# A change to a kernel

A Trainium2 kernel in raw Bass. Each change is traced through the code before it is run; then its result is given, and at the end why.

## The inputs

The reference program's inputs, by name, type and shape:

~~~text
x: float32 [12500, 128]
src: int32 [412500]
dst: int32 [412500]
edge_attr_64: float32 [412500, 64]
L0_gnn_W_in: float32 [128, 128]
L0_gnn_b_in: float32 [128]
L0_gnn_W_out: float32 [128, 128]
L0_gnn_b_out: float32 [128]
L0_gnn_w_ih: float32 [384, 256]
L0_gnn_w_hh: float32 [384, 128]
L0_gnn_b_ih: float32 [384]
L0_gnn_b_hh: float32 [384]
L1_gnn_W1: float32 [320, 128]
L1_gnn_b1: float32 [128]
L1_gnn_W2: float32 [128, 128]
L1_gnn_b2: float32 [128]
L1_gnn_Wa: float32 [64, 1]
L1_gnn_ba: float32 [1]
~~~

## The kernel

This version passes the check below. Parts that the changes do not touch are left out, as marked.

~~~python
import concourse.bass as bass
from concourse import mybir
import numpy as np
F32 = mybir.dt.float32
I32 = mybir.dt.int32
BF16 = mybir.dt.bfloat16
ALU = mybir.AluOpType
ACT = mybir.ActivationFunctionType
AXX = mybir.AxisListType.X
P = 128
N, D, E, BOND = 12500, 128, 412500, 64
NB = -(-N // P)
NPAD = NB * P
LAST = N - (NB - 1) * P
HU, HV = 13, 8
# ... lines 16 to 18 left out
assert TP * TT == E and BK >= NB
RING = 16
HALF = RING // 2
QUAD = 4
TURNS = -(-(E // P + NB) // RING)
SLOTS = TURNS * RING
assert SLOTS >= (E + NB * (P - 1)) // P
SG = 27
SCOLS = P * SG
assert SCOLS >= SLOTS + RING
# ... lines 29 to 32 left out
assert A_TURNS * RING >= (SIDE + NB * (P - 1)) // P
assert B_TURNS * RING >= (E - SIDE + 2 * NB * (P - 1)) // P
SG_S = A_TURNS * RING // P
S_COLS = 2 * P * SG_S
assert S_COLS >= S_TURNS * RING + RING
QW = 4
QUADROWS = QW * P
QPS = 5
QSTEPS = HS // HALF
QSIDE = QSTEPS // 2 * QPS
assert QSIDE >= (SIDE + NB * (QUADROWS - 1)) // QUADROWS
assert QSIDE >= (E - SIDE + NB * (P - 1) + NB * (QUADROWS - 1)) // QUADROWS
SG_Q = 5
Q_COLS = QSIDE + P * SG_Q
assert P * SG_Q >= QSIDE + QPS
MIX = 16
assert MIX >= HALF + QPS and (QSTEPS + 1) * MIX <= S_COLS
HC, CG = 110, 5
HSTEPS = TT // HC
assert HSTEPS * HC == TT and HSTEPS % 2 == 0 and HC % CG == 0 and CG * HU <= P
# ... lines 53 to 59 left out
SRC_NONE, DST_NONE = NB * P, 16000
COPIES = 5
PACKET = 11
STRIPES = 4
# ... lines 64 to 73 stand in the diff
GROUPS_D, B_GROUP, PLANES = SG * P // HALF, HS // HALF, 7
SRC_HI, SRC_LO, GATHER, LOCAL, BUCKET, SRC, DST = range(PLANES)
TRIO = 3
assert SG % TRIO == 0 and TRIO * P <= 512
GRPS = 4
DEEP = GRPS * HALF
LOOK = 2 * GRPS
assert B_GROUP % LOOK == 0 and SLOTS % (2 * DEEP) == 0
class Chain:
    def __init__(self, engine, sem):
        self.engine, self.sem, self.base, self.turn, self.per, self.n = engine, sem, 0, 0, 0, 0
    def loop(self, turn, per):
        self.turn, self.per, self.n = turn, per, 0
    def end(self, turns):
        assert self.n == self.per, (self.n, self.per)
        self.base += turns * self.per
        self.turn, self.per, self.n = 0, 0, 0
# ... lines 91 to 98 left out
    def wait(self, mark=None):
        if self.per == 0:
            self.engine.wait_ge(self.sem, self.base if mark is None else mark)
        else:
            mark = self.n if mark is None else mark
            self.engine.wait_ge(self.sem, self.turn * self.per + (self.base + mark))
# ... lines 105 to 107 left out
class Core:
    def __init__(self, nc, ins, out):
        self.nc, self.ins, self.out = nc, ins, out
# ... lines 111 to 119 left out
        self.before = sb("before", [P, P], BF16)
        self.after = sb("after", [P, P], BF16)
        self.ident_b = sb("ident_b", [P, P], BF16)
        self.ones = sb("ones", [P, P], BF16)
        self.ones_f = sb("ones_f", [P, P])
        self.zeros_b = sb("zeros_b", [P, 2], BF16)
        self.iota_b = sb("iota_b", [P, P], BF16)
# ... lines 127 to 132 stand in the diff
        self.tab = sb("tab", [P, S_COLS], I32)
        self.blk_s = sb("blk_s", [P, S_COLS], BF16)
        self.run = sb("run", [P, 2 * (NB + 1)])
        self.small = sb("small", [P, 512])
        self.flag = sb("flag", [1, 2], I32)
        self.w = sb("w", [P, 4 * D + 3 * 3 * D + 3 * D])
        self.rows = sb("rows", [1, 3 * D + 3 * D + D])
        self.b2 = sb("b2", [P, D])
        self.ba = sb("ba", [P, 1])
        self.sum_out = self.p3_flat[:, 0:(NB + 1) * (D + 1)].rearrange("p (b d) -> p b d", d=D + 1)
        self.spare = self.p3_flat[:, (NB + 1) * (D + 1):(NB + 1) * XW]
        self.bank = [nc.alloc_psum_tensor(f"bank{n}", [P, 512], F32) for n in range(8)]
        self.iota_p = self.bank[7][:, 0:P]
        def dram(name, shape, dt=F32):
            return nc.dram_tensor(name, shape, dt).ap()
# ... lines 148 to 150 left out
        self.x_pad = dram("x_padded", [NPAD, D])
# ... lines 152 to 163 left out
        self.s_xpad = nc.alloc_semaphore("x_padded_out")
        self.s_w = nc.alloc_semaphore("weights_in")
        self.s_acc0 = nc.alloc_semaphore("sums_zeroed")
    def part(self, first, words):
        return self.ring[:, first:first + words]
    def sem(self, name):
        self.stage_sems.append(self.nc.alloc_semaphore(name))
        return self.stage_sems[-1]
    def sems(self, name, n):
        return [self.sem(f"{name}{k}") for k in range(n)]
# ... lines 174 to 179 left out
def load_constants_and_count(c):
    nc, ins = c.nc, c.ins
    s_const, s_ids, s_edge = c.sem("const_in"), c.sems("ids_in", 2), c.sem("shift_in")
# ... lines 183 to 187 left out
    scratch = c.p3_flat[0:TP, :]
    raw = scratch[:, 0:2 * (TT + 1)].bitcast(I32).rearrange("p (k t) -> p k t", k=2)
    pairs = c.pairs()
    after = scratch[:, 7000:7000 + TT // 2].bitcast(BF16)
# ... lines 192 to 205 left out
    with nc.Block() as block:
        @block.sync
        def _(sp):
            ids = [ins[name].rearrange("(p t) -> p t", p=TP) for name in ("src", "dst")]
            for k in (1, 0):
                for rows in (slice(0, WHOLE), slice(WHOLE, TP)):
                    sp.dma_start(raw[rows, k, 0:TT], ids[k][rows, :]).then_inc(s_ids[k], 16)
# ... lines 213 to 219 left out
            for rows in (slice(0, WHOLE), slice(WHOLE, TP)):
                sp.dma_start(together[rows, :], pairs[rows, :, :].rearrange("p t k -> p (t k)")).then_inc(s_out, 16)
# ... lines 222 to 225 left out
        def _(act):
            act.dma_start(c.consts[:, :], ins["consts"]).then_inc(s_const, 16)
            for n, name, width, part in ((W_IN, "W_in", D, P), (W_OUT, "W_out", D, P), (W_IH1, "w_ih1", 3 * D, P),
                                         (W_IH2, "w_ih2", 3 * D, P), (W_HH, "w_hh", 3 * D, P), (W_1A, "W1a", D, P),
                                         (W_1B, "W1b", D, P), (W_2, "W2", D, P), (W_1C, "W1c", D, BOND)):
                act.dma_start(c.weight(n, width, part), ins[name]).then_inc(c.s_w, 16)
            act.dma_start(c.w[0:BOND, W_A * D:W_A * D + 1], ins["Wa"]).then_inc(c.s_w, 16)
            for n, name, width in ((B_IH, "b_ih", 3 * D), (B_HH, "b_hh", 3 * D), (B_1, "b1", D)):
                act.dma_start(c.rows[0:1, n * D:n * D + width], ins[name]).then_inc(c.s_w, 16)
            act.dma_start(c.b2[:, :], ins["b2"].to_broadcast([P, D])).then_inc(c.s_w, 16)
            act.dma_start(c.ba[:, :], ins["ba"].to_broadcast([P, 1])).then_inc(c.s_w, 16)
# ... lines 237 to 241 left out
            act.dma_start(c.x_pad[N:NPAD, :], blank_x[0:NPAD - N, :]).then_inc(s_out, 16)
            for k in (1, 0):
                act.wait_ge(s_ids[k], 32)
                nc.scalar.copy(pairs[:, :, k], raw[:, k, 0:TT]).then_inc(s_pk, 1)
# ... lines 246 to 256 left out
        def _(dve):
# ... lines 258 to 268 left out
            with dve.Fori(0, HSTEPS // 2) as i:
# ... lines 270 to 294 left out
        def _(pe):
# ... lines 296 to 299 left out
            with pe.Fori(0, HSTEPS // 2) as i:
                for n in range(2):
                    pe.wait_ge(s_dig, 4 * i + 2 * n + 2)
                    for t in range(0, HC, CG):
                        last = nc.tensor.matmul(cross, us[n][:, t:t + CG, :].rearrange("p t d -> p (t d)"),
                                                vs[n][:, t:t + CG, :].rearrange("p t d -> p (t d)"),
                                                start=False, stop=False)
                    last.then_inc(s_cnt, 1)
# ... lines 308 to 310 left out
            for t in range(CG):
                last = nc.tensor.matmul(counts, c.ident[0:CG * HU, t * HU:(t + 1) * HU],
                                        cross_s[:, t * HV:(t + 1) * HV], start=(t == 0), stop=(t == CG - 1))
            last.then_inc(s_cntd, 1)
            pe.wait_ge(s_viol, 1)
            nc.tensor.matmul(c.bank[2][0:1, 0:1], viol, c.ones_f[0:TP, 0:1], start=True, stop=True).then_inc(s_flag, 1)
def make_slot_tables(c, jobs, label, scratch):
    nc = c.nc
    part = lambda first, words: scratch[:, first:first + words]
# ... lines 320 to 326 left out
    with nc.Block() as block:
# ... lines 328 to 342 left out
        def _(dve):
            step = Chain(dve, s_step)
            step.link(nc.vector.memset(zero, 0.0))
            for k, (row, slotno, tables, col, limit, shift_by) in enumerate(jobs):
# ... lines 347 to 349 left out
                starts, blocks = part(576, sg).bitcast(I32), part(640, sg).bitcast(I32)
# ... lines 351 to 366 left out
                nc.vector.tensor_scalar(blocks, past, float(NB), None, ALU.min).then_inc(s_made, 1)
                nc.vector.tensor_scalar(nodes, past, float(NB), float(P), ALU.min, ALU.mult).then_inc(s_made, 1)
                step.link(nc.vector.tensor_tensor_scan(tiles, cnt, zero, 0.0, ALU.add, ALU.add))
                nc.vector.tensor_tensor(rest, tiles, cnt, ALU.subtract).then_inc(s_made, 1)
# ... lines 371 to 377 left out
S_STARTS, S_BLOCKS, D_STARTS, D_BLOCKS = 0, 32, 64, 96
def sort_by_dst(c):
# ... lines 380 to 382 left out
    s_sc, s_bsc = c.sems("sort_scattered", PT), c.sems("sort_bonds_scattered", PT)
# ... lines 384 to 394 left out
    run = c.run[0:TP, 0:NB]
    TU = TT // PT
    with nc.Block() as block:
# ... lines 398 to 425 left out
        def _(pe):
            unsorted = nc.tensor.value_load(c.flag[0:1, 0:1], min_val=0, max_val=E)
            with pe.If(unsorted > 0):
                with pe.Fori(0, TU) as i:
# ... lines 430 to 435 left out
        def _(pool):
            unsorted = nc.gpsimd.value_load(c.flag[0:1, 0:1], min_val=0, max_val=E)
            with pool.If(unsorted > 0):
                with pool.Fori(0, TU) as i:
# ... lines 440 to 461 left out
def list_ids_by_slot(c):
    nc = c.nc
    s_tab, s_raw, s_cast, s_turned = c.sem("l_tables"), c.sems("l_raw_in", 2), c.sem("l_cast"), c.sem("l_turned")
    s_dst, s_step, s_made, s_out = c.sem("l_dst_copied"), c.sem("l_steps"), c.sem("l_made"), c.sems("l_out", 2)
    STEPS, W = SG // TRIO, TRIO * P
    area = lambda first, words: c.p3_flat[:, first:first + words]
    starts = area(0, SG).bitcast(I32)
    blocks = area(64, SCOLS // 2).bitcast(BF16)
    raw = [area(2048 + n * 2 * W, 2 * W).bitcast(I32) for n in range(2)]
    ids = [area(4096 + n * 2 * W, 2 * W).rearrange("p (s k e) -> p s k e", s=TRIO, k=2) for n in range(2)]
    late, whole = area(5888, W).rearrange("p (g k) -> p g k", k=HALF), area(6400, W).bitcast(I32).rearrange("p (g k) -> p g k", k=HALF)
# ... lines 473 to 476 left out
    with nc.Block() as block:
        @block.sync
        def _(sp):
            with nc.allow_non_contiguous_dma(reason="one start per partition"):
                sp.dma_start(starts, c.d_tables[0].rearrange("o (s p) -> p (o s)", p=P)).then_inc(s_tab, 16)
            sp.dma_start(blocks, c.d_tables[2].to_broadcast([P, SCOLS])).then_inc(s_tab, 16)
# ... lines 483 to 500 left out
        def _(dve):
# ... lines 502 to 509 left out
            for t in range(STEPS):
# ... lines 511 to 518 left out
                step.link(nc.vector.tensor_tensor(plane(LOCAL), plane(DST), grouped(blocks[:, t * W:(t + 1) * W]), ALU.subtract))
# ... lines 520 to 522 left out
                nc.vector.tensor_scalar(plane(GATHER).bitcast(I32), plane(SRC), float(N - 1), None, ALU.min).then_inc(s_made, 1)
# ... lines 524 to 529 left out
        def _(pe):
            for t in range(STEPS):
# ... lines 532 to 534 left out
                for j in range(TRIO):
                    for k in range(2):
                        last = nc.tensor.transpose(turned[k][t % 2][:, j * P:(j + 1) * P], ids[t % 2][:, j, k, :], c.ident)
                last.then_inc(s_turned, 1)
        @block.scalar
        def _(act):
            for t in range(STEPS):
# ... lines 542 to 544 left out
                nc.scalar.copy(lists[t % 2][:, :, DST, :], grouped(turned[1][t % 2])).then_inc(s_dst, 1)
def sum_in_first(c):
    nc = c.nc
    s_tab, s_ready, s_zero, s_go = c.sem("p_tables"), c.sem("p_iota"), c.sem("p_zeroed"), c.sem("p_go")
    s_ids, s_g = c.sems("p_ids_in", LOOK), c.sems("p_gathered", DEEP)
# ... lines 550 to 556 stand in the diff
    top = DEEP * W
    hot = [c.part(top + n * HALF * P, HALF * P).rearrange("p (k b) -> p k b", k=HALF) for n in range(2)]
    top += 2 * HALF * P
    ids = [c.part(top + n * 6 * HALF, 6 * HALF).rearrange("p (f k) -> p f k", k=HALF) for n in range(LOOK)]
    top += LOOK * 6 * HALF
    his = [c.part(top + n * HALF * HU, HALF * HU).bitcast(BF16).rearrange("p (s k d) -> p s k d", s=2, k=HALF) for n in range(2)]
    top += 2 * HALF * HU
    los = [c.part(top + n * HALF * HV, HALF * HV).bitcast(BF16).rearrange("p (s k d) -> p s k d", s=2, k=HALF) for n in range(2)]
    top += 2 * HALF * HV
    cross_s = [c.part(top + s * HALF * HV, HALF * HV)[0:HALF * HU, :] for s in range(2)]
# ... lines 567 to 575 stand in the diff
        @block.sync
        def _(sp):
            def load_ids(u, g):
                sp.dma_start(ids[g][:, 0:4, :].rearrange("p f k -> p (f k)"), c.slots_d[:, bass.ds(u, 1), 0:4 * HALF]
# ... lines 580 to 586 left out
            with sp.Fori(0, TURNS_P) as i:
# ... lines 588 to 590 left out
            for g in range(LOOK):
                sp.wait_ge(s_ids[g], 32 * TURNS_P + 32)
# ... lines 593 to 595 left out
                sp.dma_start(c.cnt_dram[1 + s:2 + s, :].rearrange("o (u v) -> (o u) v", u=HU),
                             totals[:, s * HV:(s + 1) * HV]).then_inc(s_out, 16)
            sp.wait_ge(s_out, 32)
        @block.vector
# ... lines 600 to 606 stand in the diff
                u = i * LOOK + (LOOK * ahead + g)
                dve.wait_ge(s_ids[g], 32 * i + (32 * ahead + 32))
                local = ids[g][:, LOCAL, :]
                nc.vector.tensor_tensor(hot[g % 2], local.unsqueeze(2).to_broadcast([P, HALF, P]),
                                        c.iota_p.unsqueeze(1).to_broadcast([P, HALF, P]), ALU.is_equal).then_inc(s_hot, 1)
                dve.wait_ge(s_digits_read, u + 1)
                for hot_d, plane, width in ((his[g % 2], SRC_HI, HU), (los[g % 2], SRC_LO, HV)):
                    for s in range(2):
                        digit = ids[g][:, plane + 4 * s, :].bitcast(I32)
# ... lines 616 to 634 stand in the diff
                        if k % 2 == 0:
                            dve.wait_ge(s_agg, u * PAIRS + (GRPS * PAIRS + r + 1))
                        to = c.acc[:, bass.ds(blocks[k], 1), :].rearrange("p o d -> p (o d)")
                        dve.wait_ge(s_acc, u * HALF + (k + 2 * BANKS))
# ... lines 639 to 649 stand in the diff
                nc.vector.tensor_copy(cross_s[s], cross[s]).then_inc(s_cross, 1)
            dve.wait_ge(s_counted, 2)
            nc.vector.tensor_copy(totals, counts).then_inc(s_cnt, 1)
# ... lines 653 to 658 stand in the diff
                rows_k = E // COPIES
                into = c.bond_d[bass.ds(aside + k * rows_k, rows_k), :]
# ... lines 661 to 685 stand in the diff
            with pool.Fori(0, TURNS_P) as i:
                for g in range(LOOK):
                    u = i * LOOK + g
                    pool.wait_ge(s_ids[g], 32 * i + 32)
                    pool.wait_ge(s_agg, u * PAIRS + PAIRS)
                    pool.sem_inc(s_go, 1)
                    for k in range(HALF):
                        at = g % GRPS * HALF + k
                        pool.indirect_dma_start(
                            out=gath[:, at, 0:D], out_offset=None, in_=c.ins["x"],
# ... lines 696 to 698 left out
        def _(pe):
# ... lines 700 to 702 left out
            pe.wait_ge(s_zero, 2)
            def count(u, g):
                pe.wait_ge(s_digits, u * 4 + 4)
                for s in range(2):
                    last = nc.tensor.matmul(cross[s], his[g % 2][:, s, :, :].rearrange("p k d -> p (k d)"),
                                            los[g % 2][:, s, :, :].rearrange("p k d -> p (k d)"),
                                            start=False, stop=False, skip_group_check=True)
                last.then_inc(s_digits_read, 1)
            def blank(start):
                for s in range(2):
                    last = nc.tensor.matmul(cross[s], c.zeros_b[:, 0:1].to_broadcast([P, HALF * HU]),
                                            c.zeros_b[:, 0:1].to_broadcast([P, HALF * HV]),
                                            start=start, stop=not start, skip_group_check=True)
                return last
            blank(True)
            with pe.Fori(0, TURNS_P) as i:
                for g in range(LOOK):
# ... lines 720 to 722 left out
                    for r in range(PAIRS):
                        pe.wait_ge(s_acc, u * HALF + (2 * r + 2))
                        for k in range(2 * r, 2 * r + 2):
                            at = g % GRPS * HALF + k
                            pe.wait_ge(s_g[at], 32 * i + 16 * (g // GRPS + 1))
                            last = nc.tensor.matmul(c.bank[r % BANKS][:, k % 2 * W:(k % 2 + 1) * W], hot[g % 2][:, k, :],
                                                    gath[:, at, :], start=True, stop=True)
                        last.then_inc(s_agg, 1)
            blank(False).then_inc(s_counted, 1)
            pe.wait_ge(s_cross, 2)
            for s in range(2):
                for t in range(HALF):
                    last = nc.tensor.matmul(counts[:, s * HV:(s + 1) * HV], c.ident[0:HALF * HU, t * HU:(t + 1) * HU],
                                            cross_s[s][:, t * HV:(t + 1) * HV], start=(t == 0), stop=(t == HALF - 1),
                                            skip_group_check=True)
            last.then_inc(s_counted, 1)
def sort_records(c):
    nc = c.nc
    s_tab, s_run, s_first, s_go = c.sem("r_tables"), c.sem("r_run_in"), c.sem("r_first"), c.sem("r_go")
    s_ids, s_bond, s_sc = c.sems("r_ids_in", GRPS), c.sems("r_bonds_in", DEEP), c.sems("r_scattered", DEEP)
    s_hot, s_t, s_tc = c.sem("r_hot"), c.sem("r_turned"), c.sem("r_turned_copied")
    s_rank, s_read, s_x, s_xv, s_pos = (c.sem("r_ranks"), c.sem("r_ranks_read"), c.sem("r_x_done"),
# ... lines 745 to 747 left out
    top = DEEP * REC
    ids = [c.part(top + n * 4 * HALF, 4 * HALF).rearrange("p (f k) -> p f k", k=HALF) for n in range(GRPS)]
    top += GRPS * 4 * HALF
    hist = [c.part(top + n * (HALF * BK1 // 2), HALF * BK1 // 2).bitcast(BF16).rearrange("p (k b) -> p k b", k=HALF)
            for n in range(2)]
    top += HALF * BK1
# ... lines 754 to 762 stand in the diff
    pos = c.small[:, 128:128 + DEEP].bitcast(I32)
    run = c.run[0:1, :].rearrange("p (s b) -> p s b", s=2)
    ranks = c.bank[0][:, 0:QUAD * BK1].rearrange("p (k b) -> p k b", k=QUAD)
    turned = [c.bank[1 + n][:, 0:QUAD * P // 2].bitcast(BF16).rearrange("p (k b) -> p k b", k=QUAD) for n in range(2)]
    found = [c.bank[3 + n][:, :].rearrange("p (k d) -> p k d", k=QUAD) for n in range(2)]
    with nc.Block() as block:
        @block.sync
        def _(sp):
# ... lines 771 to 779 left out
            sp.dma_start(c.blk_s[:, 0:Q_COLS], c.q_tables[2].to_broadcast([P, Q_COLS])).then_inc(s_tab, 16)
            def load_bonds(u, g, turn):
                starts = slot_values(c, mybir.EngineType.SP, D_STARTS, u * HALF, HALF)
                for k, start in zip(range(g * HALF, (g + 1) * HALF), starts):
                    sp.wait_ge(s_sc[k], turn)
# ... lines 785 to 791 left out
            for part in range(SPARTS):
                if part:
                    sp.wait_ge(c.s_copy[part + 1], 16)
                with sp.Fori(part * (TURNS_R // SPARTS), (part + 1) * (TURNS_R // SPARTS)) as i:
# ... lines 796 to 808 left out
        def _(dve):
# ... lines 810 to 832 left out
            with dve.Fori(0, TURNS_R) as i:
# ... lines 834 to 838 left out
        def _(pe):
            pe.sem_inc(s_xv, 4)
            pe.wait_ge(s_run, 32)
            def count(weights, j, q):
                hot_src = hist[q // 2 % 2][:, QUAD * q % HALF + j, :]
                return nc.tensor.matmul(ranks[:, j, :], weights[:, :], hot_src, start=False, stop=False,
                                        skip_group_check=True)
            def add_total(first, last, j, q):
                hot_src = hist[q // 2 % 2][:, QUAD * q % HALF + j, :]
                return nc.tensor.matmul(ranks[:, first:last, :], c.ones[:, :],
                                        hot_src.unsqueeze(1).to_broadcast([P, last - first, BK1]),
                                        start=False, stop=False, skip_group_check=True)
            def turn_hot(i, q):
                pe.wait_ge(s_hot, i * QUADS + (2 * (q // 2) + 1))
                pe.wait_ge(s_tc, i * QUADS + (q + 1))
                for j in range(QUAD):
                    last = nc.tensor.transpose(turned[q % 2][:, j, :], hot[q // 2 % 2][:, QUAD * q % HALF + j, :], c.ident_b[:, :])
                last.then_inc(s_t, 1)
            def rank(i, q):
                pe.wait_ge(s_hot, i * QUADS + (2 * (q // 2) + 2))
                for j in range(QUAD):
                    last = count(c.before, j, q)
                    if j < QUAD - 1:
                        add_total(j + 1, QUAD, j, q)
                last.then_inc(s_rank, 1)
# ... lines 864 to 867 left out
                    if j:
                        add_total(0, j, j, q)
            def find(i, q):
                blocks = slot_values(c, mybir.EngineType.PE, D_BLOCKS, i * DEEP + QUAD * q, QUAD)
# ... lines 872 to 881 stand in the diff
            for s in range(2):
                nc.tensor.matmul(ranks, c.ones_f[0:1, :], run[:, s, :].unsqueeze(1).to_broadcast([1, QUAD, BK1]),
                                 start=True, stop=False, skip_group_check=True)
                with pe.Fori(s * (TURNS_R // 2), (s + 1) * (TURNS_R // 2)) as i:
# ... lines 886 to 891 left out
        def _(act):
            def copy_hot(i, q):
                act.wait_ge(s_t, i * QUADS + (q + 1))
                nc.scalar.copy(hot_t[q % 2], turned[q % 2]).then_inc(s_tc, 1)
            copy_hot(0, 0)
            with act.Fori(0, TURNS_R) as i:
                for q in range(QUADS):
# ... lines 899 to 903 left out
                    nc.scalar.copy(rec[:, ks, IDS:IDS + 2], ids[q // 2][:, 2:4, QUAD * q % HALF:QUAD * q % HALF + QUAD]
                                   .rearrange("p j k -> p k j")).then_inc(s_xv, 1)
                    act.wait_ge(s_x, i * QUADS + (q + 1))
                    nc.scalar.copy(rec[:, ks, XS:XS + D], found[q % 2]).then_inc(s_xv, 1)
        @block.gpsimd
        def _(pool):
            pool.wait_ge(s_first, 1)
            for s in range(2):
                with pool.Fori(s * (TURNS_R // 2), (s + 1) * (TURNS_R // 2)) as i:
# ... lines 913 to 922 left out
def sum_rest(c):
    nc = c.nc
    s_zero, s_step, s_go = c.sem("s_zeroed"), c.sem("s_steps"), c.sem("s_go")
    s_ids, s_win, s_g = c.sems("s_ids_in", LOOK), c.sems("s_windows_in", 4), c.sems("s_gathered", DEEP)
# ... lines 927 to 929 left out
    PAIRS, IN_BANKS, W = HALF // 2, 2, D + 1
    GROUPS = ((0, 3), (3, QPS))
    gath = c.part(0, DEEP * W).rearrange("p (k r) -> p k r", k=DEEP)
    top = DEEP * W
# ... lines 934 to 938 left out
    assert top + LOOK * 2 * HALF <= RINGW
# ... lines 940 to 943 left out
    with nc.Block() as block:
        @block.sync
        def _(sp):
# ... lines 947 to 960 left out
            for n, edges in enumerate(c.edges):
                with sp.Fori(n * (QSTEPS // 2 // LOOK), (n + 1) * (QSTEPS // 2 // LOOK)) as i:
# ... lines 963 to 971 left out
        def _(dve):
            step = Chain(dve, s_step)
            nc.vector.memset(gath[:, :, D:W], 1.0).then_inc(s_zero, 1)
            nc.vector.memset(c.sum_out, 0.0).then_inc(s_zero, 1)
            dve.wait_ge(s_zero, 2)
# ... lines 977 to 981 left out
            def prepare_out(i, g, h, ahead=0):
# ... lines 983 to 985 left out
                step.link(nc.vector.tensor_tensor(
                    lo.rearrange("p (j k) -> p j k", k=QW), win[:, g % 2 * QPS + a:g % 2 * QPS + b, :, 0],
                    c.blk_s[:, bass.ds(i * (LOOK * QPS) + ((g + LOOK * ahead) * QPS + a), b - a)]
                    .unsqueeze(2).to_broadcast([P, b - a, QW]), ALU.subtract))
# ... lines 990 to 992 left out
            def add_in(u, r, blocks):
                dve.wait_ge(s_agg_in, u * PAIRS + (GRPS * PAIRS + r + 1))
                for k in range(2 * r, 2 * r + 2):
                    to = c.acc[:, bass.ds(blocks[k], 1), :].rearrange("p o d -> p (o d)")
# ... lines 997 to 999 left out
            def add_out(u, j, blocks):
                dve.wait_ge(s_agg_out, u * QPS + (2 * QPS + j + 1))
                to = c.sum_out[:, bass.ds(blocks[HALF + j], 1), :].rearrange("p o d -> p (o d)")
# ... lines 1003 to 1007 left out
            with dve.Fori(0, QSTEPS // LOOK) as i:
                step.loop(i, LOOK * 2)
                for g in range(LOOK):
                    u, g1, ahead = i * LOOK + g, (g + 1) % LOOK, (g + 1) // LOOK
                    prepare_in(i, g1, ahead)
                    blocks = slot_values(c, mybir.EngineType.DVE, S_BLOCKS, u * MIX, HALF + QPS)
                    add_out(u, 0, blocks)
                    add_in(u, 0, blocks)
                    add_out(u, 1, blocks)
                    add_out(u, 2, blocks)
# ... lines 1018 to 1028 left out
        def _(pool):
            pool.wait_ge(s_zero, 2)
# ... lines 1031 to 1042 left out
        def _(pe):
# ... lines 1044 to 1047 left out
            pe.wait_ge(s_zero, 2)
            def sum_out(u, g, j):
# ... lines 1050 to 1053 left out
                for k in range(QW):
                    last = nc.tensor.matmul(out_bank[j], hot_out[:, j * QW + k, :], win[:, g % 2 * QPS + j, k, 2:2 + W],
                                            start=(k == 0), stop=(k == QW - 1))
                last.then_inc(s_agg_out, 1)
            def sum_in(i, g, r):
# ... lines 1059 to 1062 left out
                for k in range(2 * r, 2 * r + 2):
                    pe.wait_ge(s_g[g % GRPS * HALF + k], 16 * (LOOK // GRPS) * i + 16 * (g // GRPS + 1))
                    last = nc.tensor.matmul(in_bank[r % IN_BANKS][:, k % 2 * W:(k % 2 + 1) * W], hot_in[:, g % 2 * HALF + k, :],
                                            gath[:, g % GRPS * HALF + k, :], start=True, stop=True)
                last.then_inc(s_agg_in, 1)
# ... lines 1068 to 1079 left out
def node_update(c):
    nc, ins = c.nc, c.ins
    s_go, s_tab = c.sem("go3"), c.sem("n_tables")
    s_in, s_step, s_t, s_tc = c.sems("n_in", XSLOTS), c.sem("n_steps"), c.sem("n_transposed"), c.sem("n_copied")
    s_zero, s_col, s_fold, s_folded = c.sem("n_zeroed"), c.sem("n_bias_in"), c.sem("n_folds"), c.sem("n_folds_copied")
    s_bias, s_biases, s_rc, s_mean = c.sem("n_bias_pieces"), c.sems("n_bias_rows", 3), c.sem("n_counts"), c.sem("n_means")
    s_gate, s_sig, s_pre, s_tanh = c.sem("n_gates"), c.sem("n_sig"), c.sem("n_pre"), c.sem("n_tanh")
    s_y, s_var, s_std, s_h, s_ht, s_htc = c.sem("n_y"), c.sem("n_var"), c.sem("n_std"), c.sem("n_h"), c.sem("n_ht"), c.sem("n_htc")
    s_pq, s_high, s_q, s_rem, s_mid, s_low = (c.sem("n_pq"), c.sem("n_p_high"), c.sem("n_q_copied"), c.sem("n_p_rest"),
                                              c.sem("n_p_mid"), c.sem("n_p_low"))
    s_hout, s_qout = c.sems("n_h_out", 2), c.sems("n_q_out", 2)
    W = D + 1
    top = [0]
    def place(words, part=P, dt=F32):
# ... lines 1094 to 1120 left out
    with nc.Block() as block:
        @block.sync
        def _(sp):
            sp.wait_ge(s_zero, 4)
            with nc.allow_non_contiguous_dma(reason="one value per partition"):
                sp.dma_start(col_in[:, 0:1], ins["b_in"]).then_inc(s_col, 16)
                sp.dma_start(col_out[:, 1:2], ins["b_out"]).then_inc(s_col, 16)
            for n in range(XSLOTS):
                sp.dma_start(xs[n], c.x_pad[n * P:(n + 1) * P, :]).then_inc(s_in[n], 16)
            sp.dma_start(c.tab[S_STARTS:S_STARTS + 1, :], c.s_tables[0]).then_inc(s_tab, 16)
            sp.dma_start(c.tab[S_BLOCKS:S_BLOCKS + 1, :], c.s_tables[1]).then_inc(s_tab, 16)
            sp.dma_start(c.blk_s[:, :], c.s_tables[2].to_broadcast([P, S_COLS])).then_inc(s_tab, 16)
# ... lines 1133 to 1137 left out
            def reload(i, j):
                b = i * TURN + j
                sp.wait_ge(s_y, b + 1)
                sp.dma_start(xs[j % XSLOTS], c.x_pad[bass.ds((b + XSLOTS) * P, P), :]).then_inc(s_in[j % XSLOTS], 16)
# ... lines 1142 to 1148 left out
        def _(dve):
            step = Chain(dve, s_step)
            nc.vector.memset(col_in, 0.0).then_inc(s_zero, 1)
            nc.vector.memset(col_out, 0.0).then_inc(s_zero, 1)
            nc.vector.memset(third, 0.0).then_inc(s_zero, 1)
            dve.wait_ge(s_zero, 3)
            nc.vector.memset(third[:, 2:3], 1.0).then_inc(s_zero, 1)
            nc.vector.memset(has, 1.0).then_inc(s_zero, 1)
            step.mark(nc.vector.tensor_scalar(rc_in, c.acc[:, :, D], 1.0, None, ALU.max))
            step.mark(nc.vector.tensor_scalar(rc_out, c.sum_out[:, :, D], 1.0, None, ALU.max))
            dve.wait_ge(s_zero, 5)
# ... lines 1160 to 1179 left out
            nc.vector.tensor_tensor(piece[0], rest, piece[1], ALU.subtract).then_inc(s_bias, 1)
            nc.vector.tensor_tensor(b1_piece[0], b1_rest, b1_piece[1], ALU.subtract).then_inc(s_bias, 1)
            def gru(i, j):
# ... lines 1183 to 1190 left out
                nc.vector.tensor_tensor(y, keep, drop, ALU.subtract).then_inc(s_y, 1)
# ... lines 1192 to 1210 left out
            def normalise(b, n, turn):
                if not isinstance(turn, int):
                    dve.wait_ge(s_hout[n], 16 * turn)
                    dve.wait_ge(s_ht, b - 1)
                nc.vector.tensor_scalar(h1[n], flat(nodes[:, bass.ds(b, 1), :]), mv[:, bass.ds(b, 1), 0],
                                        rstd[:, bass.ds(b, 1)], ALU.subtract, ALU.mult).then_inc(s_h, 1)
            def split(b, n):
                parts = flat(c.p3_b[:, bass.ds(b, 1), :])
                dve.wait_ge(s_high, b + 1)
                nc.vector.tensor_tensor(rem[n], c.bank[2 + n][:, 0:D], parts[:, 0:D], ALU.subtract).then_inc(s_rem, 1)
            def lowest(b, n):
                parts = flat(c.p3_b[:, bass.ds(b, 1), :])
                dve.wait_ge(s_mid, b + 1)
                nc.vector.tensor_tensor(parts[:, 2 * D:3 * D], rem[n], parts[:, D:2 * D], ALU.subtract).then_inc(s_low, 1)
# ... lines 1225 to 1234 left out
            dve.wait_ge(s_low, NB)
        @block.tensor
        def _(pe):
            pe.wait_ge(c.s_w, 15 * 16)
            pe.wait_ge(s_zero, 4)
# ... lines 1240 to 1242 left out
            nc.tensor.matmul(c.bank[2][:, 0:3 * D], col_in, c.weight(W_IH1, 3 * D), start=True, stop=False,
                             skip_group_check=True)
            nc.tensor.matmul(c.bank[2][:, 0:3 * D], col_out, c.weight(W_IH2, 3 * D), start=False, stop=False,
                             skip_group_check=True)
            nc.tensor.matmul(c.bank[2][:, 0:2 * D], third, row(B_HH, 2 * D), start=False, stop=False,
                             skip_group_check=True)
            nc.tensor.matmul(c.bank[2][:, 0:3 * D], third, row(B_IH, 3 * D), start=False, stop=True,
                             skip_group_check=True)
# ... lines 1251 to 1269 left out
            def gate(i, j):
# ... lines 1271 to 1274 left out
                nc.tensor.matmul(gates[n][:, 0:3 * D], in_t, c.weight(W_IH1, 3 * D), start=True, stop=False,
                                 skip_group_check=True)
                nc.tensor.matmul(gates[n][:, 0:3 * D], out_t, c.weight(W_IH2, 3 * D), start=False, stop=False,
                                 skip_group_check=True)
                nc.tensor.matmul(gates[n][:, 0:2 * D], x_t, c.weight(W_HH, 2 * D), start=False, stop=False,
                                 skip_group_check=True)
                nc.tensor.matmul(gates[n][:, 0:3 * D], has_t[n], rows9[:, 0:3 * D], start=False, stop=True,
                                 skip_group_check=True)
# ... lines 1283 to 1298 left out
            def products(b, n):
                pe.wait_ge(s_htc, b + 3)
                if not isinstance(b, int) or b > 1:
                    pe.wait_ge(s_rem, b - 1)
# ... lines 1303 to 1318 left out
        def _(act):
# ... lines 1320 to 1324 left out
            def copy(b, n):
                act.wait_ge(s_t, b + 3)
                act.wait_ge(s_gate, b + 1)
                nc.scalar.copy(m_t[n], turned[n][:, 0:3 * P]).then_inc(s_tc, 1)
                nc.scalar.copy(has_t[n], turned[n][0:9, 3 * P:4 * P]).then_inc(s_tc, 1)
# ... lines 1330 to 1352 left out
            def copy_h(b, n):
# ... lines 1354 to 1356 left out
                nc.scalar.copy(hT[n], turned[n][:, 0:P]).then_inc(s_htc, 1)
            def pieces(i, n):
                b = 2 * i + n
                parts = flat(c.p3_b[:, bass.ds(b, 1), :])
                act.wait_ge(s_pq, b + 1)
                nc.scalar.copy(parts[:, 0:D], c.bank[2 + n][:, 0:D]).then_inc(s_high, 1)
                if not isinstance(i, int) or i:
                    act.wait_ge(s_qout[n], 16 * i)
                nc.scalar.copy(q[n], c.bank[4 + n][:, 0:D]).then_inc(s_q, 1)
                act.wait_ge(s_rem, b + 1)
                nc.scalar.copy(parts[:, D:2 * D], rem[n]).then_inc(s_mid, 1)
# ... lines 1368 to 1392 left out
def messages(c):
    nc = c.nc
    s_zero, s_step, s_go = c.sem("m_zeroed"), c.sem("m_steps"), c.sem("m_go")
    s_ld, s_g = c.sems("m_loaded", RING), c.sems("m_gathered", RING)
    s_idx, s_hot, s_t, s_tc, s_x = c.sem("m_index"), c.sem("m_onehot"), c.sem("m_transposed"), c.sem("m_t_copied"), c.sem("m_pre_done")
    s_pre, s_w, s_msg, s_agg, s_acc = c.sem("m_pre_added"), c.sem("m_weights"), c.sem("m_msg"), c.sem("m_sum_done"), c.sem("m_added")
    EW = BOND + 2
    top = RING * EW
# ... lines 1401 to 1407 left out
    hot_t = [c.part(top + n * (QUAD * P // 2), QUAD * P // 2).bitcast(BF16) for n in range(2)]
# ... lines 1409 to 1415 left out
    with nc.Block() as block:
# ... lines 1417 to 1426 left out
        def find(dve, step, i, g):
# ... lines 1428 to 1430 left out
            nc.vector.tensor_scalar(gidx[g], edge[:, a:b, IDS + 1], float(N - 1), None, ALU.min).then_inc(s_idx, 1)
# ... lines 1432 to 1438 left out
        def _(dve):
            step = Chain(dve, s_step)
            nc.vector.memset(c.acc[:, :, :], 0.0).then_inc(s_zero, 1)
            nc.vector.memset(gath[:, :, D:D + 1], 0.0).then_inc(s_zero, 1)
            nc.vector.memset(c.p3[:, NB, :], 0.0).then_inc(s_zero, 1)
            dve.wait_ge(s_zero, 3)
# ... lines 1445 to 1448 left out
            def add_gathered(i, q):
                dve.wait_ge(s_x, i * QUADS + (q + 1))
                for k in range(QUAD * q, QUAD * (q + 1)):
                    dve.wait_ge(s_g[k], 16 * i + 16)
                for h in range(2):
                    rows = gath[:, QUAD * q + 2 * h:QUAD * q + 2 * h + 2, :]
                    x = x_bank[h][:, 0:2 * (D + 1)].rearrange("p (k d) -> p k d", k=2)
                    nc.vector.tensor_tensor(rows[:, :, 0:D], x[:, :, 0:D], rows[:, :, 0:D], ALU.add).then_inc(s_pre, 1)
                    nc.vector.tensor_copy(rows[:, :, D], x[:, :, D]).then_inc(s_pre, 1)
            add_gathered(0, 0)
            with dve.Fori(0, S_TURNS) as i:
# ... lines 1460 to 1469 left out
                blocks = slot_values(c, mybir.EngineType.DVE, S_BLOCKS, i * RING, HALF)
# ... lines 1471 to 1479 left out
                blocks = slot_values(c, mybir.EngineType.DVE, S_BLOCKS, i * RING + HALF, HALF)
# ... lines 1481 to 1487 left out
        def _(pool):
            pool.wait_ge(s_zero, 3)
# ... lines 1490 to 1505 left out
        def _(pe):
# ... lines 1507 to 1510 left out
            pe.wait_ge(s_zero, 3)
            def transposes(i, q, first=False):
# ... lines 1513 to 1519 left out
                for j in range(QUAD):
                    last = nc.tensor.transpose(b_bank[q % 2][0:BOND, j * P:(j + 1) * P],
                                               edge[:, QUAD * q + j, 0:BOND], c.ident)
                last.then_inc(s_t, 1)
            def products(i, q):
                blocks = slot_values(c, mybir.EngineType.PE, S_BLOCKS, i * RING + QUAD * q, QUAD)
                pe.wait_ge(s_tc, i * (2 * QUADS) + 2 * (q + 1))
                for j in range(QUAD):
# ... lines 1528 to 1531 left out
                    nc.tensor.matmul(out, bond, c.weight(W_1C, D + 1, BOND), start=True, stop=False,
                                     skip_group_check=True)
                    p = c.p3_b[:, bass.ds(blocks[j], 1), :].rearrange("p o d -> p (o d)")
                    nc.tensor.matmul(out[:, 0:D], hot, p[:, 0:D], start=False, stop=False, skip_group_check=True)
                    nc.tensor.matmul(out[:, 0:D], hot, p[:, D:2 * D], start=False, stop=False,
                                     skip_group_check=True)
                    last = nc.tensor.matmul(out[:, 0:D], hot,
p[:, 2 * D:3 * D],
                                            start=False, stop=True, skip_group_check=True)
                last.then_inc(s_x, 1)
# ... lines 1542 to 1545 left out
            with pe.Fori(0, S_TURNS) as i:
                def sum_up(q):
                    for r in range(2 * q, 2 * q + 2):
                        pe.wait_ge(s_acc, i * RING + (2 * r + 2))
                        pe.wait_ge(s_msg, i * RING + (2 * r + 2 + RING))
                        for j in range(2):
                            k = 2 * r + j
                            last = nc.tensor.matmul(sums[r % 2][:, j * (D + 1):(j + 1) * (D + 1)], onehot[:, k, :],
                                                    msg[:, k, :], start=True, stop=True)
                        last.then_inc(s_agg, 1)
# ... lines 1556 to 1560 left out
        def _(act):
            def copies(i, q, first=False):
                act.wait_ge(s_t, i * QUADS + (q + 1 + QUADS))
                if not first:
                    act.wait_ge(s_x, i * QUADS + (q - 1))
                nc.scalar.copy(hot_t[q % 2], t_bank[q % 2][:, :]).then_inc(s_tc, 1)
                nc.scalar.copy(bond_t[q % 2], b_bank[q % 2][0:BOND, :]).then_inc(s_tc, 1)
# ... lines 1568 to 1584 left out
def finish(c):
    nc = c.nc
    s_go = c.sem("go5")
    s_step, s_in, s_t, s_tc, s_y2, s_y, s_var, s_std = (c.sem("f_steps"), c.sems("f_in", 2), c.sem("f_t"), c.sem("f_tc"),
# ... lines 1589 to 1601 left out
    with nc.Block() as block:
        @block.sync
        def _(sp):
# ... lines 1605 to 1612 left out
            sp.dma_start(c.out[(NB - 1) * P:N, :], nodes[0:LAST, NB - 1, :]).then_inc(s_out, 16)
# ... lines 1614 to 1683 left out
def kernel(x, src, dst, edge_attr_64, L0_gnn_W_in, L0_gnn_b_in, L0_gnn_W_out, L0_gnn_b_out, L0_gnn_w_ih,
# ... lines 1685 to 1703 left out
    given, ins = {}, {}
    for name, array in arrays.items():
        given[f"in_{name}"] = np.ascontiguousarray(array)
        ins[name] = nc.dram_tensor(f"in_{name}", array.shape, mybir.dt.from_np(array.dtype), kind="ExternalInput").ap()
# ... lines 1708 to 1710 left out
~~~

## The check

Each version is built for the chip and then run in the instruction-level simulator with its race detector on. The run must end, and the outputs must be finite and agree with the reference within bounds. A version can fail by a data race, a semaphore race, a deadlock, NaN or inf, wrong values, a read of memory that it has not written, or a refusal by the build. The simulator fills memory that was never written with NaN and refuses most reads of bytes that still belong to an earlier tile.

## Change 1, to the kernel above

~~~diff
--- before.py
+++ after.py
@@ -64,10 +64,6 @@
 assert E % (COPIES * STRIPES * PACKET) == 0
 SPARTS = 4
 assert TURNS % SPARTS == 0
-XPARTS = 14
-XB = NB // XPARTS
-assert XB * XPARTS == NB and XPARTS % 2 == 0
-XFROM = 19
 XSLOTS = 7
 WHOLE = TP // 16 * 16
 RINGW = 10528
@@ -127,6 +123,7 @@
         self.p3 = sb("p3", [P, NB + 1, XW])
         self.p3_flat = self.p3[:, :, :].rearrange("p a b -> p (a b)")
         self.p3_b = self.p3_flat.bitcast(BF16).rearrange("p (b d) -> p b d", d=PIECES)
+        self.p3_x = self.p3_flat[:, 0:(NB + 1) * D].rearrange("p (b d) -> p b d", d=D)
         self.acc = sb("acc", [P, NB + 1, D + 1])
         self.acc_flat = self.acc[:, :, :].rearrange("p a b -> p (a b)")
         self.ring = sb("ring", [P, RINGW])
@@ -550,7 +547,7 @@
     s_hot, s_digits, s_agg, s_acc = c.sem("p_hot"), c.sem("p_digit_hot"), c.sem("p_summed"), c.sem("p_added")
     s_digits_read, s_counted, s_cross = c.sem("p_digits_read"), c.sem("p_counted"), c.sem("p_cross_copied")
     s_cnt, s_out = c.sem("p_counts"), c.sem("p_counts_out")
-    s_x, s_high, s_rem, s_mid, s_low = c.sems("p_x_in", 2), c.sem("p_x_high"), c.sem("p_x_rest"), c.sem("p_x_mid"), c.sem("p_x_low")
+    s_x = c.sem("p_x_in")
     PAIRS, BANKS, W = HALF // 2, 4, D + 1
     TURNS_P = B_GROUP // LOOK
     gath = c.part(0, DEEP * W).rearrange("p (k r) -> p k r", k=DEEP)
@@ -567,9 +564,6 @@
     top += 2 * HALF * HV
     totals = c.part(top, 2 * HV)[0:HU, :]
     assert top + 2 * HV <= RINGW
-    x = [c.blk_s[:, 2 * n * XB * D:2 * (n + 1) * XB * D].bitcast(F32).rearrange("p (b d) -> p b d", d=D) for n in range(2)]
-    rows = c.x_pad.rearrange("(b p) d -> p b d", p=P)
-    pieces = lambda n, k: c.p3_b[:, bass.ds(n * XB, XB), k * D:(k + 1) * D]
     cross = [c.bank[4 + s][0:HALF * HU, 0:HALF * HV] for s in range(2)]
     counts = c.bank[6][0:HU, 0:2 * HV]
     with nc.Block() as block:
@@ -600,7 +594,7 @@
         def _(dve):
             nc.vector.tensor_copy(c.iota_p, c.iota).then_inc(s_ready, 1)
             nc.vector.memset(gath[:, :, D:W], 1.0).then_inc(s_zero, 1)
-            nc.vector.memset(c.p3_b[:, NB, :], 0.0).then_inc(s_zero, 1)
+            nc.vector.memset(c.p3_x[:, NB - 1:NB + 1, :], 0.0).then_inc(s_zero, 1)
             dve.wait_ge(s_zero, 2)
             dve.wait_ge(s_ready, 1)
             def mark(i, g, ahead=0):
@@ -616,19 +610,10 @@
                         nc.vector.tensor_tensor(hot_d[:, s, :, :], digit.unsqueeze(2).to_broadcast([P, HALF, width]),
                                                 c.iota_p[:, 0:width].unsqueeze(1).to_broadcast([P, HALF, width]),
                                                 ALU.is_equal).then_inc(s_digits, 1)
-            def rest_of_x(n, part):
-                dve.wait_ge(s_high, n + 1)
-                nc.vector.tensor_tensor(x[part], x[part], pieces(n, 0), ALU.subtract).then_inc(s_rem, 1)
-            def low_of_x(n, part):
-                dve.wait_ge(s_mid, n + 1)
-                nc.vector.tensor_tensor(pieces(n, 2), x[part], pieces(n, 1), ALU.subtract).then_inc(s_low, 1)
-            def turn(i, split=None):
+            def turn(i):
                 for g in range(LOOK):
                     u = i * LOOK + g
                     mark(i, (g + 1) % LOOK, ahead=(g + 1) // LOOK)
-                    if split is not None and g % 2 == 0:
-                        part = g // 4
-                        low_of_x(split * 2 + part, part) if g % 4 else rest_of_x(split * 2 + part, part)
                     blocks = slot_values(c, mybir.EngineType.DVE, D_BLOCKS, u * HALF, HALF)
                     for k in range(HALF):
                         r, cols = k // 2, slice(k % 2 * W, (k % 2 + 1) * W)
@@ -639,11 +624,8 @@
                         nc.vector.tensor_tensor(to, c.bank[r % BANKS][:, cols], to, ALU.add).then_inc(s_acc, 1)
             mark(0, 0)
             dve.wait_ge(s_tab, 32)
-            with dve.Fori(0, XFROM) as i:
+            with dve.Fori(0, TURNS_P) as i:
                 turn(i)
-            with dve.Fori(0, XPARTS // 2) as i:
-                turn(i + XFROM, split=i)
-            dve.wait_ge(s_low, XPARTS)
             dve.wait_ge(s_acc, HS + 2 * BANKS)
             dve.wait_ge(s_counted, 1)
             for s in range(2):
@@ -653,6 +635,9 @@
             dve.wait_ge(s_cnt, 1)
         @block.scalar
         def _(act):
+            act.wait_ge(s_zero, 2)
+            act.dma_start(c.p3_x[:, 0:NB - 1, :], c.ins["x"][0:(NB - 1) * P, :].rearrange("(b p) d -> p b d", p=P)).then_inc(s_x, 16)
+            act.dma_start(c.p3_x[0:LAST, NB - 1, :], c.ins["x"][(NB - 1) * P:N, :]).then_inc(s_x, 16)
             act.dma_start(c.x_pad[0:N, :], c.ins["x"]).then_inc(c.s_xpad, 16)
             aside = nc.scalar.value_load(c.flag[0:1, 1:2], min_val=0, max_val=E + P)
             for k in range(COPIES):
@@ -661,25 +646,8 @@
                 act.dma_start(into.rearrange("(s a r) b -> a s (r b)", s=STRIPES, r=PACKET),
                               c.ins["bond"][k * rows_k:(k + 1) * rows_k, :].rearrange(
                                   "(s a r) b -> a s (r b)", s=STRIPES, r=PACKET)).then_inc(c.s_copy[k], 16)
+            act.wait_ge(s_x, 32)
             act.wait_ge(c.s_xpad, 16)
-            act.wait_ge(s_zero, 2)
-            def load(n, part):
-                act.dma_start(x[part], rows[:, bass.ds(n * XB, XB), :]).then_inc(s_x[part], 16)
-            def split(i, part):
-                n = 2 * i + part
-                act.wait_ge(s_x[part], 16 * i + 16)
-                nc.scalar.copy(pieces(n, 0), x[part]).then_inc(s_high, 1)
-                act.wait_ge(s_rem, n + 1)
-                nc.scalar.copy(pieces(n, 1), x[part]).then_inc(s_mid, 1)
-            for part in range(2):
-                load(part, part)
-            with act.Fori(0, XPARTS // 2 - 1) as i:
-                for part in range(2):
-                    split(i, part)
-                    act.wait_ge(s_low, 2 * i + (part + 1))
-                    load(2 * i + (part + 2), part)
-            for part in range(2):
-                split(XPARTS // 2 - 1, part)
         @block.gpsimd
         def _(pool):
             pool.wait_ge(s_zero, 2)
@@ -754,9 +722,8 @@
     hot = [c.part(top + n * (HALF * P // 2), HALF * P // 2).bitcast(BF16).rearrange("p (k b) -> p k b", k=HALF)
            for n in range(2)]
     top += HALF * P
-    hot_t = [c.part(top + n * (QUAD * P // 2), QUAD * P // 2).bitcast(BF16).rearrange("p (k b) -> p k b", k=QUAD)
-             for n in range(2)]
-    top += QUAD * P
+    hot_t = [c.part(top + n * QUAD * P, QUAD * P).rearrange("p (k b) -> p k b", k=QUAD) for n in range(2)]
+    top += 2 * QUAD * P
     junk = c.part(top, QUAD * BK1).rearrange("p (k b) -> p k b", k=QUAD)
     assert top + QUAD * BK1 <= RINGW
     posf = c.small[:, 64:64 + DEEP].rearrange("p (q j) -> p q j", j=QUAD)
@@ -872,10 +839,9 @@
                 pe.wait_ge(s_tc, i * QUADS + (q + 3))
                 pe.wait_ge(s_xv, i * (2 * QUADS) + 2 * (q + 1))
                 for j in range(QUAD):
-                    x = c.p3_b[:, bass.ds(blocks[j], 1), :].rearrange("p o d -> p (o d)")
-                    for n in (2, 1, 0):
-                        last = nc.tensor.matmul(found[q % 2][:, j, :], hot_t[q % 2][:, j, :], x[:, n * D:(n + 1) * D],
-                                                start=(n == 2), stop=(n == 0), skip_group_check=True)
+                    x = c.p3_x[:, bass.ds(blocks[j], 1), :].rearrange("p o d -> p (o d)")
+                    last = nc.tensor.matmul(found[q % 2][:, j, :], hot_t[q % 2][:, j, :], x, start=True, stop=True,
+                                            skip_group_check=True)
                 last.then_inc(s_x, 1)
             pe.sem_inc(s_tc, 2)
             turn_hot(0, 0)
~~~

### Trace

1. Hunks in order.
 - The constants `XPARTS`, `XB` and `XFROM` go.
 - `p3_x` is a new fp32 view of words 0 to 99*128 = 12672 of `p3_flat`.
 - In `sum_in_first`, `s_x` becomes one semaphore, and the four piece semaphores go.
 - The `blk_s` staging, `rows` and `pieces` go.
 - The memset moves to `p3_x` blocks NB-1 and NB.
 - `turn` loses `split`, and the two DVE loops become one.
 - ACT gains a wait and two DMAs into `p3_x`, plus `act.wait_ge(s_x, 32)`, and loses its splitting loops.
 - In `sort_records`, `hot_t` becomes fp32 with twice the words.
 - `find` does one matmul per slot in place of three.

2. View bounds. NB = 98 and D = 128. `sum_out` already takes (NB+1)*(D+1) = 12771 words of the same flat tensor, so 12672 is inside it. `c.spare` begins at word 12771, past the new view, so a user of spare cannot touch it. The view has the same form as `sum_out`: a slice, then a rearrange.

3. Loop count. Does one loop of TURNS_P equal the two old ones? E//P = 3222, plus 98 is 3320, so TURNS = 208 and SLOTS = 3328. HS is on a line left out. The old pair ran 19 + 7 = 26 turns, and HS = SLOTS/2 = 1664 gives B_GROUP = 208 and TURNS_P = 208/8 = 26. PE and GpSimd already run `Fori(0, TURNS_P)`. The first turn has u = 0..7, turn 19 has u = 152..159, and the last has u = 200..207. The closing `dve.wait_ge(s_acc, HS + 2 * BANKS)` matches 208*8 additions plus the lead of 8. Counts agree.

4. Removed semaphores. The increments of `s_high`, `s_mid`, `s_rem` and `s_low` go with their helpers. Their waits were in `rest_of_x`, `low_of_x` and ACT `split`, plus the loop wait on `s_low` and `dve.wait_ge(s_low, XPARTS)`. All are in removed lines, so no printed wait is orphaned.

5. Memset against DMA. DVE issues the gath memset and then `memset(c.p3_x[:, NB - 1:NB + 1, :], 0.0)`, each adding 1 to `s_zero`. ACT begins with `act.wait_ge(s_zero, 2)`. Both printed increments must land for 2, so the second DMA, which overwrites rows 0..83 of block 97, cannot land under the memset. The wait needs nothing from ACT itself, so no cycle forms: DVE reaches both memsets before any wait of its own.

6. Coverage of `p3_x`.
 - LAST = 12500 - 97*128 = 84.
 - The first DMA has destination [128, 97, 128] and source `x[0:12416]` seen as p b d, also [128, 97, 128]. It puts node b*128+p at partition p, block b.
 - The second has destination [84, 128] and source `x[12416:12500]`, which is [84, 128].
 - Rows 84..127 of block 97 and all of block 98 are zero by memset.

 Is there an unwritten word that 0*NaN could turn into NaN in a matmul? Blocks 0..96 are full, 97 is full after memset and DMA, and 98 is zero. `D_BLOCKS` values are clipped by `tensor_scalar(blocks, past, float(NB), None, ALU.min)`, so index 98 is the greatest. Every readable word is written.

7. DMA legality. Both run on the ACT queue, fp32 to fp32, with no cast, SBUF to the partition in dim 0 and a contiguous last dim of 512 bytes. The Trainium skill's DMA page sets a limit of 65,535 descriptors per engine. The first DMA uses k = 16, and 128*97/16 = 776 reads per engine. The second has 84 partitions, so k = 14. Both are far below.

8. Completion. `s_x` carries two DMAs in flight. The DMA page warns that intermediate values say nothing about which of two finished. The only wait is 32, the total of both, so both have landed. ACT then waits on `c.s_xpad` and leaves the block. The reader is PE in `sort_records`, a later Block. ACT has observed both completions before it can join the block's end.

9. Other users of those p3 bytes. `list_ids_by_slot` used `p3_flat` areas in an earlier Block. Apart from DVE's memset of `p3_x`, the printed DVE, PE and GpSimd code inside `sum_in_first` does not touch p3. The slot-table scratch between this stage and `sort_records` is on a line left out. The old bf16 pieces also covered words 0 to 12672 and had to survive the same interval, so scratch there would have spoiled them too. After `sort_records`, `sum_rest` does `nc.vector.memset(c.sum_out, 0.0)`, which follows the last `find` by a Block.

10. Later reliance on the old layout. `messages` reads `c.p3_b` pieces 0..2 for blocks 0..98. `node_update` writes all three through `pieces` and `lowest`, and block 98 is zeroed by `memset(c.p3[:, NB, :], 0.0)` in `messages`. Nothing printed relies on the x pieces.

11. Space in `sort_records`. REC and BK1 are set on unseen lines. `rec[:, ks, XS:XS + D]`, 64 bond words, two ids and a count word suggest REC = 195, so DEEP*REC = 32*195 = 6240 words. `ids` adds 4*32 = 128, giving 6368. BK1 is at most 128, as four fit in bank 0, so `hist` adds at most 1024, giving 7392. `hot` adds 1024, giving 8416. `hot_t` adds 2*512 = 1024, giving 9440. `junk` adds at most 512, giving 9952, which is 576 words or 2304 bytes per partition below 10528. With BK1 = 104 the total is 9664. Each `hot_t[n]` slice is 512 words, [P, 4, 128] fp32, and the two abut without overlap.

12. ACT copy. `nc.scalar.copy(hot_t[q % 2], turned[q % 2])` reads bf16 from PSUM and writes fp32 to SBUF, with both shapes [P, 4, P]. The PSUM page allows ScalarE reads of any dtype. Values 0 and 1 stay exact.

13. Matmul in `find`. `hot_t[:, j, :]` is stationary [128, 128] fp32, and x is moving [128, 128] fp32 with a register-held block. The output is 128 fp32 columns of bank 3 or 4. Both operands are fp32, as in the fp32 count matmul with `c.ident` and `cross_s`. Mixed dtypes would be the hazard, and the only writer of `hot_t` printed writes the new view.

 Does `start=True` for each j damage neighbours in the bank? It clears bits over the 2 KiB bank, not data. Each slot is complete in its one matmul, so j = 0 keeps columns 0..127 while j = 1 writes 128..255. Nothing accumulates afterwards.

14. Reuse of `hot_t` and `found`. `find` still waits for `s_tc` at q+3 and `s_xv` at 2*(q+1), and gives one `s_x` increment on the last of four matmuls. For q = 0 that gives 1, and ACT waits `i * QUADS + (q + 1)` = 1. One increment per quad as before, and matmuls complete in order, so the last covers all four. The buffer swap is unchanged.

15. Values. The old form summed three bf16 pieces to rebuild x, and the new one multiplies fp32 x by a single 1.0 and adds zeros. Only rounding inside an fp32 pass could differ, and the node path already uses fp32 matmuls within the bounds.

16. Forecast. No fault was followed to a failure. The riskiest new access is PE's read of `p3_x` in `find`. It is closed by `act.wait_ge(s_x, 32)` before the block ends, with `act.wait_ge(s_zero, 2)` ordering the memset under it. What remains is the unseen REC, BK1 and scratch lines. A pass is expected.

Verdict before the run: it passes the check (chance of passing: 89 in 100).

### Result

The version passed the check. It also gave the right result on a Trainium2 chip.

## Why change 1 passed

A near version failed with a data race:

~~~text
RaceCondition: Single-core race (core 0)
READ(x_padded) without proper synchronization with prior op WRITE(x_padded) that updates x_padded_out to 16, but this READ only waited on x_padded_out >= 0. Both are SDMA packets (numbered per (queue, engine) ring, over the whole run, in the order their producers registered them): prior is packets on HWDGE queue of Activation (qActDynamicHW) engines 0,1,2,3,4,5,6,7,8,9,10,11,12,13,14,15 (#22 on engine 0); current is packets on HWDGE queue of SP (qSPDynamicHW) engines 0,1,2,3,4,5,6,7,8,9,10,11,12,13,14,15 (#5533 on engine 0): different DMA queues, and nothing but a waited semaphore orders packe [cut]
[cut]
~~~

From that version to this one:

~~~diff
--- before.py
+++ after.py
@@ -648,4 +648,5 @@
                                   "(s a r) b -> a s (r b)", s=STRIPES, r=PACKET)).then_inc(c.s_copy[k], 16)
             act.wait_ge(s_x, 32)
+            act.wait_ge(c.s_xpad, 16)
         @block.gpsimd
         def _(pool):
~~~

The easiest place to break is `c.x_pad`, not the new view. ACT issues `act.dma_start(c.x_pad[0:N, :], c.ins["x"]).then_inc(c.s_xpad, 16)`. Before the change the same block read it back through `rows`, so `act.wait_ge(c.s_xpad, 16)` stood in front of those loads. The change deletes those loads, and the wait then looks idle. It is not: `node_update` reads the tensor on SP's queue, by `sp.dma_start(xs[n], c.x_pad[n * P:(n + 1) * P, :])`, and no printed line there waits on `s_xpad`.

The rule is the DMA skill page's: only the full completion count shows that the data has landed, and queues are not ordered with each other. ACT observes 16 before leaving the block. That this carries over to SP in a later Block is shown by the pair of runs.

The near version differs only by lacking that wait. Its message names a WRITE of `x_padded` on Activation's queue and a READ on SP's queue that "only waited on x_padded_out >= 0". The reading instruction is likely the `xs[n]` load, since the message does not name it.

The new table is safe as well: `act.wait_ge(s_zero, 2)` puts the memset under the loads, and `act.wait_ge(s_x, 32)` is the total of both DMAs before `find` reads `p3_x`.

The trace in hindsight. The forecast was right. Steps 5, 6 and 8 decided it for `p3_x`: memset before load, full coverage, and 32 as the sum of two increments. Step 8 mentions the wait on `c.s_xpad` but never asks who still needs it, and step 16 ranks the `p3_x` read as riskiest, so the access that the near version broke was not examined. Step 3 inferred HS = 1664 from a left-out line, step 11 guessed REC, and step 9 left the slot-table scratch open. The pass settles that the space assertion holds and that nothing harmful overwrites `p3_x`. The fp32 rounding doubt of step 15 is settled too, by the right results in the simulator and on the chip.

To carry over. When a change removes the local readers of a DRAM tensor, check whether the completion wait that stood before them also orders a reader on another queue in a later block, and keep it if so.
